# A change to a kernel

A Trainium2 kernel in raw Bass. Each change is traced through the code before it is run; then its result is given, and at the end why.

## The inputs

From the reference program:

~~~python
kernel_name = 'mk_gnn_preln_d2_gnn_r32_376f50'
~~~

The reference program's inputs, by name, type and shape:

~~~text
x: float32 [50000, 128]
src: int32 [25000]
dst: int32 [25000]
edge_attr_64: float32 [25000, 64]
L0_gnn_W_embed: float32 [128, 128]
L0_gnn_a_src: float32 [4, 32]
L0_gnn_a_dst: float32 [4, 32]
L0_gnn_W_lin: float32 [128, 128]
L0_gnn_bias: float32 [128]
L1_gnn_W1: float32 [320, 128]
L1_gnn_b1: float32 [128]
L1_gnn_W2: float32 [128, 128]
L1_gnn_b2: float32 [128]
L1_gnn_Wa: float32 [64, 1]
L1_gnn_ba: float32 [1]
~~~

## The kernel

This version passes the check below. Parts that the changes do not touch are left out, as marked.

~~~python
from contextlib import ExitStack
import concourse.bass as bass
from concourse import mybir
F32 = mybir.dt.float32
BF16 = mybir.dt.bfloat16
I32 = mybir.dt.int32
U8 = mybir.dt.uint8
ALU = mybir.AluOpType
ACT = mybir.ActivationFunctionType
AX_X = mybir.AxisListType.X
P = 128
D = 128
# ... lines 13 to 20 left out
def gnn_program(nc, x, src, dst, bond, w_embed, a_src, a_dst, w_lin, bias0, w1, b1, w2, b2, wa, ba, out):
# ... lines 22 to 26 left out
    ITS = COLS // COLS_PER_IT
# ... lines 28 to 38 left out
    W = 2 * D
# ... lines 40 to 47 left out
    with ctx:
        def sb(name, shape, dt=F32):
            return ctx.enter_context(nc.sbuf_tensor(name, shape, dt))
        def sem(name):
            return ctx.enter_context(nc.semaphore(name))
        ps = [ctx.enter_context(nc.psum_tensor(f"bank{i}", [P, 512], F32)) for i in range(8)]
        G4 = COLS_PER_IT
        HW = D + HEADS
        H = sb("H", [P, COLS * HW])
        H3 = H[:, :].rearrange("p (j w) -> p j w", w=HW)
        Z = H3[:, :, D:HW]
        BD = sb("BD", [P, COLS * BOND])
# ... lines 60 to 134 left out
        def col(j):
            return bass.ds(j * HW, D)
# ... lines 137 to 139 left out
        ld_xn = [sem(f"l0_nodes{u}") for u in range(4)]
        ld_xe = [[sem(f"l0_gathered{u}{c}") for c in range(G4)] for u in range(4)]
# ... lines 142 to 144 left out
        def edge_gathers(pool, it, landed, first=False):
            for c in range(G4):
                if it >= AHEAD + 4:
                    pool.wait_ge(out_taken, G4 * (it - 4) + c + 1)
                for s in range(2):
                    pool.indirect_dma_start(XA[it % 4][:, c, SRC - s, :], None, x,
                                            bass.IndirectOffsetOnAxis(idx0[:, s, c:c + 1] if first else gidx[:, edge(it, c), s:s + 1], 0),
# ... lines 152 to 156 left out
        ld_idx, ld_w, ld_bias, ld_first = sem("ld_idx"), sem("ld_w"), sem("ld_bias"), sem("ld_first")
        def load_first(eng, s, keys):
            eng.dma_start(idx0[:, s, :], bass.AP(tensor=keys.tensor, offset=0, ap=[[COLS, P], [1, G4]])).then_inc(ld_first, 16)
        ix_known, ix_again, ld_again = sem("ix_known"), sem("ix_again"), sem("ld_again")
        pads_set, tri_init, consts, zeroed, wchain = (sem(n) for n in (
            "pads_set", "tri_init", "consts", "zeroed", "wchain"))
        (checked, summed, order_known, ld_all, ranks_ready, rank_copied, rank_go, ranked_out, ld_ranked, lanes_set, counted) = (
            sem(n) for n in ("checked", "summed", "order_known", "ld_all", "ranks_ready", "rank_copied", "rank_go", "ranked_out",
                             "ld_ranked", "lanes_set", "counted"))
        dummy_rows, b_parts = sem("dummy_rows"), sem("b_parts")
        bond_tail, bond_rows, bond_zero, ld_unranked = (sem(n) for n in ("bond_tail", "bond_rows", "bond_zero", "ld_unranked"))
# ... lines 168 to 215 left out
        def setup_gpsimd(pool):
# ... lines 217 to 231 left out
            with pool.If(pool.value_load(unsorted[0:1, 0:1]) > 0):
# ... lines 233 to 236 left out
                with pool.Fori(0, COLS) as j:
                    nc.gpsimd.tensor_copy(rank1[:, :], rank[:, bass.ds(j, 1)]).then_inc(rank_copied, 1)
                    nc.gpsimd.tensor_copy(pair1[:, :], pairs[:, bass.ds(j, 1), :].rearrange("p o s -> p (o s)")).then_inc(rank_copied, 1)
                    nc.gpsimd.tensor_copy(bond1[:, :], H[:, bass.ds(j * BOND, BOND)]).then_inc(rank_copied, 1)
                    pool.wait_ge(rank_copied, 3 * j + 3)
                    pool.sem_inc(rank_go, 1)
                    pool.indirect_dma_start(ranked, bass.IndirectOffsetOnAxis(rank1[:, 0:1], 0), pair1[:, :], None,
                                            bounds_check=lim, oob_is_err=True).then_inc(ranked_out, 16)
                    pool.indirect_dma_start(bonds, bass.IndirectOffsetOnAxis(rank1[:, 0:1], 0), bond1[:, :], None,
                                            bounds_check=lim, oob_is_err=True).then_inc(ranked_out, 16)
                    pool.wait_ge(ranked_out, 32 * j + 32)
                    pool.sem_inc(rank_go, 1)
# ... lines 249 to 256 left out
        def setup_vector(dve):
# ... lines 258 to 298 left out
            with dve.If(dve.value_load(unsorted[0:1, 0:1]) > 0):
# ... lines 300 to 311 left out
                with dve.Fori(0, COLS) as j:
                    k = key0[:, bass.ds(j, 1)]
# ... lines 314 to 319 left out
                    for c in range(NCH):
                        keys = H[:, c * CH * COLS:(c + 1) * CH * COLS]
                        before = ltri[:, P + c * CH:P + (c + 1) * CH].rearrange("p (q o) -> p q o", o=1).to_broadcast([P, CH, COLS])
                        chain_j(nc.vector.scalar_tensor_tensor(hit, keys, k, ltri[:, 0:1].to_broadcast([P, CH * COLS]),
                                                               ALU.is_lt, ALU.mult, accum_out=count[:, c, bass.ds(j, 1)]))
                        chain_j(nc.vector.scalar_tensor_tensor(hit3, keys.rearrange("p (q j) -> p q j", j=COLS), k, before,
                                                               ALU.is_equal, ALU.mult, accum_out=count[:, NCH + c, bass.ds(j, 1)]))
                    chain_j(nc.vector.tensor_scalar(left, lane, lane[:, bass.ds(j, 1)], None, ALU.is_lt))
                    chain_j(nc.vector.scalar_tensor_tensor(hit[:, 0:COLS], key0[:, :], k, left, ALU.is_equal, ALU.mult,
                                                           accum_out=count[:, 2 * NCH, bass.ds(j, 1)]))
# ... lines 330 to 368 left out
        def upto(it, last):
            return not isinstance(it, int) or it <= last
        run = ZD[:, :, :]
        s_shift, s_exp = sem("sm_shifted"), sem("sm_exp")
        BS4 = [BD[:, 4096 + u * 512:4608 + u * 512].rearrange("p (c d) -> p c d", d=D) for u in range(4)]
        ld_b = [sem(f"sc_base{u}") for u in range(4)]
        def cols_of(it):
            return bass.ds(it * G4 * D, G4 * D)
# ... lines 377 to 379 left out
        st_o = [[sem(f"l0_stored{u}{half}") for half in range(2)] for u in range(4)]
        st_b = [sem(f"l0_spilled{u}") for u in range(4)]
        var_ready, std_ready, norm_ready, re_ready, rn_ready = (sem(n) for n in (
            "l0_var", "l0_std", "l0_norm", "l0_edge_rows", "l0_node_rows"))
        t_ready, ts_ready, mm_done, h_taken, out_taken = (sem(n) for n in (
            "l0_transposed", "l0_ts", "l0_products", "l0_h_taken", "l0_out_taken"))
        h1_ready, rows_done = sem("l0_h1"), sem("l0_rows")
        prepared, vchain = sem("l0_prepared"), sem("l0_vchain")
# ... lines 388 to 413 left out
        def rows_sync(sp, flag):
# ... lines 415 to 422 left out
            for it in range(STOP):
# ... lines 424 to 435 left out
                if it < PIECES:
                    n = E // PIECES
                    sp.dma_start(bonds2[bass.ds(flag * (P * COLS) + it * n, n), :].rearrange("e c -> (e c)").rearrange("(a m) -> a m", a=P),
# ... lines 439 to 664 left out
        def rows_scalar(act):
            def take_h(it, g):
                act.wait_ge(mm_done, G4 * it + g + 1)
                nc.scalar.copy(H3[:, edge(it, g):edge(it, g) + 1, :], psA[g % 2][:, 0:HW].unsqueeze(1)).then_inc(h_taken, 1)
# ... lines 669 to 705 left out
                    if g == 0 and it + 1 < STOP:
                        act.wait_ge(norm_ready, it + 2 if ahead(it + 1) else rows_turn(it + 1))
                    if nodes(it - 2):
                        normal_rows(it - 2, g)
                    if g == 3 and ahead(it + 2):
                        root((it + 2) % 4, 0, LN if nodes(it - 1) else 16, it + 3)
                    if g == 3 and it + 2 == ITS:
                        root(ITS % 4, 16, LN, rows_turn(ITS))
                    if g == 1 and edges(it + 1) and not ahead(it + 1):
                        if nodes(it - 1):
                            root((it + 2) % 4, 16, LN, rows_turn(it + 2))
                        root((it + 1) % 4, 0, 16, late_turn(it + 1))
            for n in range(2):
                root(n, 0, 16, n + 1)
            act.wait_ge(norm_ready, 1)
            scale_nodes(0, 0)
            scale_nodes(0, 1)
            for it in range(STOP):
                if it == 2:
                    act.wait_ge(dummy_rows, 16 * 4)
                    act.wait_ge(bond_tail, 16)
                body(it)
            take_h(STOP - 1, G4 - 1)
            nc.scalar.activation(std[:, 0, 0:1], epsc[:, :], ACT.Exp)
            for n in range(2):
                hs = slice(2 * n, 2 * n + 2)
                act.wait_ge(s_shift, n + 1)
                nc.scalar.activation(Z[:, :, hs], Z[:, :, hs], ACT.Exp).then_inc(s_exp, 1)
        def rows_tensor(pe):
            def flip(it, g):
                u = it % 4
                if edges(it):
                    pe.wait_ge(re_ready, edge(it, g) + 1)
                if nodes(it):
                    pe.wait_ge(rn_ready, G4 * it + g + 1)
                if G4 * it + g >= 2:
                    pe.wait_ge(ts_ready, G4 * it + g - 1)
                rows = (OT[u][:, g, 0:D], OT[u][:, g, 2 * D:3 * D], OT[u][:, g, 4 * D:5 * D], XA[u][:, g, SRC, :])
                for q in range(0 if nodes(it) else 2, 4 if edges(it) else 2):
                    last = nc.tensor.transpose(psT[g % 2][:, q * D:(q + 1) * D], rows[q], ident[:, :])
                last.then_inc(t_ready, 1)
            def product(it, g):
                a, b, t = psA[g % 2], psB[g], TS[:, g % 2, :]
                if it:
                    pe.wait_ge(out_taken, G4 * it + g - 3)
                if edges(it) and edge(it, g) >= 2:
                    pe.wait_ge(h_taken, edge(it, g) - 1)
                lo, hi = 0 if nodes(it) else 2 * D, 3 * D + HEADS if edges(it) else 2 * D
                nc.tensor.matmul(b[:, lo:hi], on3[:, :], b3[:, 0, lo:hi], start=True, stop=False, skip_group_check=True)
                pe.wait_ge(ts_ready, G4 * it + g + 1)
                if edges(it):
                    nc.tensor.matmul(a[:, 0:D + HEADS], t[:, SRC * D:(SRC + 1) * D], wes[:, :], start=True, stop=True, skip_group_check=True)
                if nodes(it):
                    for r in range(2):
                        last = nc.tensor.matmul(b[:, r * D:(r + 1) * D], t[:, r * D:(r + 1) * D], wls[:, 0:D],
                                                start=False, stop=r == 1 and not edges(it), skip_group_check=True)
                if edges(it):
                    last = nc.tensor.matmul(b[:, 2 * D:3 * D + HEADS], t[:, DST * D:(DST + 1) * D], wls[:, :],
                                            start=False, stop=True, skip_group_check=True)
                last.then_inc(mm_done, 1)
            flip(0, 0)
            pe.wait_ge(ld_w, 16 * 11)
            pe.wait_ge(b_parts, 1)
            for it in range(STOP):
                for g in range(G4):
                    if g < G4 - 1:
                        flip(it, g + 1)
                    elif it + 1 < STOP:
                        flip(it + 1, 0)
                    product(it, g)
        RO4 = [BD[:, a:a + 1024].rearrange("p (c w) -> p c w", w=W) for a in (3072, 0, 1024, 2048)]
        HR, TAILROW = BD[:, 8192:8448], BD[:, 8448:8576]
        DG = [BD[:, 8704 + u * 512:9216 + u * 512].rearrange("p (c q) -> p c q", q=P) for u in range(4)]
        TW, JOIN = BD[:, 10752:10752 + HW], BD[:, 10884:10884 + D]
        rec = BD[:, 11012:11076].rearrange("p (n c h) -> p n c h", n=4, h=HEADS)
        small = BD[:, 11076:11108].rearrange("p (n h) -> p n h", h=HEADS)
        tot, drop = small[:, 0:2, :], small[:, 2:4, :]
        w_head, w_tail, denom = small[:, 4, :], TW[:, D:HW], small[:, 5, :]
        m_h, m_t = (Nf[:, 512 + n * 256:768 + n * 256] for n in range(2))
        p_h, p_t = (Nf[:, 1024 + n * 256:1280 + n * 256] for n in range(2))
# ... lines 786 to 792 stand in the diff
        sc_diag, sc_dgo, sc_picked, sc_keys, sc_ends, sc_drop, sc_weights, sc_masks, sc_tailw = (sem("sc_" + n) for n in (
            "diagonals", "diag_go", "picked", "keys", "ends", "drop", "weights", "masks", "tail_weighed"))
        sc_lgo = sem("sc_load_go")
        sc_gathers = sem("sc_gather_indices")
        FETCH = 4
        BC4 = [BD[:, 6144 + u * 256:6400 + u * 256] for u in range(4)]
        ld_c = [sem(f"ms_bonds{u}") for u in range(4)]
        def blk(it):
            return it * -1 + (ITS - 1)
        def load_bonds(sp, it, u):
            sp.dma_start(BC4[u], bonds.rearrange("(p j) c -> p (j c)", j=COLS)[:, bass.ds(blk(it) * (G4 * BOND), G4 * BOND)]
# ... lines 804 to 818 stand in the diff
            sp.wait_ge(sc_gathers, 2)
            with nc.allow_non_contiguous_dma(reason="one index per partition"):
                for k in range(len(ROWED)):
                    sp.dma_start(srow[:, k * P:(k + 1) * P], ocol[:, k:k + 1]).then_inc(ld_srow, 16)
            sp.wait_ge(bond_rows, 16 * PIECES)
            sp.wait_ge(bond_tail, 16)
            for n in range(4):
                load_bonds(sp, n, n)
        def sums_vector(dve):
            PRE = 3
            STEPS = 10
            extra = [0]
            def mark(ins):
                ins.then_inc(sc_chain, 1)
            def body(it, u, k):
                before = past(k) or u
                base = PRE + STEPS * it + extra[0]
                more = upto(it, ITS - 2)
                def need(n):
                    dve.wait_ge(sc_chain, base + n)
                par, prev = u % 2, 1 - u % 2
                at = bass.ds(it * G4, G4)
                hv = H3[:, at, 0:D]
                pv = Z[:, at, :].unsqueeze(3).to_broadcast([P, G4, HEADS, HD])
                h3 = hv.rearrange("p c (h d) -> p c h d", d=HD)
                after = bass.ds(it * G4 + G4, G4)
                def step(c):
                    j = it * G4 + c
                    left_of = col(j if isinstance(it, int) and j == 0 else j - 1)
                    mark(nc.vector.scalar_tensor_tensor(H[:, col(j)], H[:, left_of], same[:, bass.ds(j, 1)], H[:, col(j)],
                                                        ALU.mult, ALU.add))
                need(0)
                mark(nc.vector.tensor_tensor(h3, h3, pv, ALU.mult))
                if before:
                    dve.wait_ge(sc_std, it)
                    mark(nc.vector.reciprocal(rstd[:, prev, 0:G4], std[:, prev, 0:G4]))
                else:
                    mark(nc.vector.memset(rstd[:, prev, 0:G4], 0.0))
                need(2)
                step(0)
                if before:
                    mark(nc.vector.tensor_tensor(rstd[:, prev, 0:G4], rstd[:, prev, 0:G4], emask[:, bass.ds(it * G4 - G4, G4)],
                                                 ALU.mult))
                else:
                    mark(nc.vector.memset(nmr[:, prev, 0:G4], 0.0))
                if more:
                    mark(nc.vector.reciprocal(rec[:, par, :, :], run[:, after, :]))
                else:
                    mark(nc.vector.memset(rec[:, par, :, :], 0.0))
                need(5)
                step(1)
                if before:
                    nc.vector.scalar_tensor_tensor(nmr[:, prev, 0:G4], mean_of(prev)[:, 0:G4], -1.0, rstd[:, prev, 0:G4],
                                                   ALU.mult, ALU.mult).then_inc(sc_norm, 1)
                if more:
                    mark(nc.vector.tensor_tensor(rec[:, 2 + par, :, :], rec[:, par, :, :],
                                                 rsrc[:, after].unsqueeze(2).to_broadcast([P, G4, HEADS]), ALU.mult))
                else:
                    mark(nc.vector.memset(rec[:, 2 + par, :, :], 0.0))
                need(7)
                step(2)
                if more:
                    mark(nc.vector.tensor_tensor(Z[:, after, :], Z[:, after, :], rec[:, 2 + par, :, :], ALU.mult))
                else:
                    mark(nc.vector.memset(rec[:, par, :, :], 0.0))
                need(9)
# ... lines 885 to 891 stand in the diff
                need(10)
                nc.vector.tensor_tensor(RO4[u][:, :, D:W], hv, BS4[u], ALU.add).then_inc(sc_x1, 1)
                if before:
                    dve.wait_ge(sc_h1, it)
                    last4 = RO4[(u + 3) % 4]
                    nc.vector.tensor_tensor(last4[:, :, D:W], last4[:, :, D:W], last4[:, :, 0:D], ALU.add).then_inc(sc_rows, 1)
                dve.wait_ge(sc_x1, it + 1)
                for pair in range(2):
                    last = nc.vector.bn_stats(st[:, par, pair, :], RO4[u][:, 2 * pair:2 * pair + 2, D:W].rearrange("p c d -> p d c"))
                last.then_inc(sc_var, 1)
                if it == DOUBLED:
                    nc.vector.tensor_scalar(gsrc, gsrc, 2.0, None, ALU.mult).then_inc(sc_gathers, 1)
                if it == DOUBLED + 2:
                    first = blk(ROWED[-1]) * G4 + LANE
                    dve.wait_ge(sc_gathers, 1)
                    nc.vector.tensor_scalar(ocol[:, ::-1], gidx[:, first::G4 * SPAN, 0][:, 0:len(ROWED)], float(ROWB), None,
                                            ALU.mult).then_inc(sc_gathers, 1)
                if isinstance(it, int) and it == ITS - 4:
                    join_weights(base + STEPS)
                if isinstance(it, int) and it == ITS - 3:
                    weights()
            def join_weights(at):
                n = [at]
                def link(ins):
                    n[0] += 1
                    ins.then_inc(sc_chain, 1)
                    dve.wait_ge(sc_chain, n[0])
                dve.wait_ge(sc_keys, 1)
                keyr = ps[0][:, 0:2 * P]
                nc.vector.scalar_tensor_tensor(tail_mask, keyr[:, P:2 * P], key0[:, 0:1], ltri[:, P:2 * P], ALU.is_equal, ALU.mult)
                nc.vector.scalar_tensor_tensor(carry_mask, keyr[:, 0:P], key0[:, COLS - 1:COLS], utri[:, :], ALU.is_equal, ALU.mult
                                               ).then_inc(sc_masks, 1)
                nc.vector.tensor_scalar(m_h, keyr, key0[:, 0:1], None, ALU.is_equal)
                link(nc.vector.tensor_scalar(m_t, keyr, key0[:, COLS - 1:COLS], None, ALU.is_equal))
                nc.vector.tensor_scalar(p_h, m_h, -1.0, BIG, ALU.add, ALU.mult)
                link(nc.vector.tensor_scalar(p_t, m_t, -1.0, BIG, ALU.add, ALU.mult))
                dve.wait_ge(sc_ends, 1)
                for s, m in enumerate((p_h, p_t)):
                    for half in range(2):
                        last = nc.vector.tensor_tensor(work[:, s, :, half * P:(half + 1) * P],
                                                       ps[1 + half][:, :].rearrange("p (h q) -> p h q", q=P),
                                                       m[:, half * P:(half + 1) * P].unsqueeze(1).to_broadcast([P, HEADS, P]), ALU.add)
                link(last)
                for s in range(2):
                    last = nc.vector.tensor_reduce(tot[:, s, :], work[:, s, :, :], AX_X, ALU.max)
                link(last)
                nc.vector.tensor_tensor(drop[:, 0, :], edge_max[:, 0, :], tot[:, 0, :], ALU.subtract)
                nc.vector.tensor_tensor(drop[:, 1, :], edge_max[:, 1, :], tot[:, 1, :], ALU.subtract).then_inc(sc_drop, 1)
                extra[0] = n[0] - at
            def weights():
                dve.wait_ge(sc_weights, 1)
                nc.vector.tensor_tensor(w_head, drop[:, 0, :], run[:, 0, :], ALU.mult)
                mark(nc.vector.tensor_tensor(w_tail, drop[:, 1, :], run[:, COLS - 1, :], ALU.mult))
                extra[0] += 1
            rows_stored(dve, 3)
            mark(nc.vector.reciprocal(rec[:, 1, :, :], run[:, 0:G4, :]))
            dve.wait_ge(sc_chain, 1)
            mark(nc.vector.tensor_tensor(rec[:, 3, :, :], rec[:, 1, :, :], rsrc[:, 0:G4].unsqueeze(2).to_broadcast([P, G4, HEADS]),
                                         ALU.mult))
            dve.wait_ge(sc_chain, 2)
            mark(nc.vector.tensor_tensor(Z[:, 0:G4, :], Z[:, 0:G4, :], rec[:, 3, :, :], ALU.mult))
            every4(dve, body)
            n = [PRE + STEPS * ITS + extra[0]]
            def link(ins):
                n[0] += 1
                ins.then_inc(sc_chain, 1)
                dve.wait_ge(sc_chain, n[0])
            heads3 = "p (h d) -> p h d"
            def per_head(v):
                return v.unsqueeze(2).to_broadcast([P, HEADS, HD])
            nc.vector.tensor_tensor(TW[:, 0:D].rearrange(heads3, d=HD), H[:, col(COLS - 1)].rearrange(heads3, d=HD),
                                    per_head(w_tail), ALU.mult).then_inc(sc_tailw, 1)
            dve.wait_ge(sc_std, ITS)
            link(nc.vector.reciprocal(rstd[:, 0, 0:G4], std[:, 0, 0:G4]))
            link(nc.vector.tensor_tensor(rstd[:, 0, 0:G4], rstd[:, 0, 0:G4], emask[:, COLS - G4:COLS], ALU.mult))
            nc.vector.scalar_tensor_tensor(nmr[:, 0, 0:G4], mean_of(0)[:, 0:G4], -1.0, rstd[:, 0, 0:G4],
                                           ALU.mult, ALU.mult).then_inc(sc_norm, 1)
            dve.wait_ge(sc_picked, ITS)
            link(nc.vector.tensor_tensor(JOIN.rearrange(heads3, d=HD), ps[5][:, 0:D].rearrange(heads3, d=HD),
                                         per_head(w_head), ALU.mult))
            dve.wait_ge(sc_carry, 1)
            nc.vector.scalar_tensor_tensor(denom, ps[7][:, D:HW], 1e-30, w_head, ALU.max, ALU.add).then_inc(sc_chain, 1)
            n[0] += 1
            link(nc.vector.tensor_tensor(JOIN, ps[7][:, 0:D], JOIN, ALU.add))
            link(nc.vector.reciprocal(denom, denom))
            link(nc.vector.tensor_tensor(JOIN.rearrange(heads3, d=HD), JOIN.rearrange(heads3, d=HD), per_head(denom), ALU.mult))
            link(nc.vector.tensor_tensor(HR[:, D:W], ps[6][:, 0:D], JOIN, ALU.add))
            link(stats(HR[:, D:W], 0))
            moments(link, 1, 0, 1, sc_var)
            dve.wait_ge(sc_h1, ITS)
            nc.vector.tensor_tensor(RO4[0][:, :, D:W], RO4[0][:, :, D:W], RO4[0][:, :, 0:D], ALU.add).then_inc(sc_rows, 1)
            dve.wait_ge(sc_std, ITS + 1)
            link(nc.vector.reciprocal(rstd[:, 1, 0:1], std[:, 1, 0:1]))
            link(nc.vector.tensor_tensor(rstd[:, 1, 0:1], rstd[:, 1, 0:1], hashead[:, :], ALU.mult))
            nc.vector.scalar_tensor_tensor(nmr[:, 1, 0:1], sa[:, 1, 0:1], -0.5, rstd[:, 1, 0:1],
                                           ALU.mult, ALU.mult).then_inc(sc_norm, 1)
            dve.wait_ge(sc_h1, ITS + 1)
            nc.vector.tensor_tensor(HR[:, D:W], HR[:, D:W], HR[:, 0:D], ALU.add).then_inc(sc_rows, 1)
            dve.wait_ge(sc_tail, 1)
            nc.vector.tensor_copy(TAILROW, ps[7][:, 0:D]).then_inc(sc_tailrow, 1)
        def sums_tensor(pe):
            pe.wait_ge(ts_ready, G4 * STOP)
            pe.wait_ge(h_taken, G4 * ITS)
            pe.wait_ge(s_shift, 2)
            for q in range(2):
                last = nc.tensor.transpose(ps[0][:, q * P:(q + 1) * P], key0[:, q * (COLS - 1):q * (COLS - 1) + 1].to_broadcast([P, P]),
                                           ident[:, :])
            last.then_inc(sc_keys, 1)
            for q in range(2):
                for h in range(HEADS):
                    last = nc.tensor.transpose(ps[1 + q][:, h * P:(h + 1) * P], edge_max[:, q, h:h + 1].to_broadcast([P, P]),
                                               ident[:, :])
            last.then_inc(sc_ends, 1)
            def body(it, u, k):
                pe.wait_ge(sc_diag, it + 1)
                pe.wait_ge(sc_x1, it + 1)
                for c in range(G4):
                    first = isinstance(it, int) and it == 0 and c == 0
                    final = isinstance(it, int) and it == ITS - 1 and c == G4 - 1
                    nc.tensor.matmul(ps[6][:, 0:D], DG[u][:, c, :], BS4[u][:, c, :], start=first, stop=final, skip_group_check=True)
                    last = nc.tensor.matmul(ps[5][:, 0:D], DG[u][:, c, :], H[:, col(it * G4 + c)], start=first, stop=final,
                                            skip_group_check=True)
                last.then_inc(sc_picked, 1)
            every4(pe, body)
            pe.wait_ge(sc_tailw, 1)
            nc.tensor.matmul(ps[7][:, 0:HW], carry_mask, TW, start=True, stop=True).then_inc(sc_carry, 1)
            pe.wait_ge(sc_h1, ITS + 1)
            nc.tensor.matmul(ps[7][:, 0:D], tail_mask, HR[:, 0:D], start=True, stop=True).then_inc(sc_tail, 1)
        def sums_scalar(act):
            def root(par, lo, hi, spread):
                nc.scalar.activation(std[:, par, lo:hi], spread, ACT.Sqrt, bias=epsc[:, 0:1], scale=1.0 / D).then_inc(sc_std, 1)
            def diagonals(it, u):
                act.sem_inc(sc_dgo, 1)
# ... lines 1025 to 1030 stand in the diff
                root(par, 0, G4, spread_of(par)[:, 0:G4])
                if upto(it, ITS - 3):
                    if past(k) or u > 1:
                        act.wait_ge(sc_picked, it - 1)
                    diagonals(it + 2, (u + 2) % 4)
                act.wait_ge(sc_norm, it + 1)
                for c in range(G4):
# ... lines 1038 to 1043 stand in the diff
                    nc.scalar.activation(var[:, 0, 0:1], epsc[:, :], ACT.Sqrt)
            rows_stored(act, 2, 3)
# ... lines 1046 to 1051 stand in the diff
            nc.scalar.activation(HR[:, 0:D], HR[:, D:W], ACT.Relu, bias=nmr[:, 1, 0:1], scale=rstd[:, 1, 0:1]).then_inc(sc_h1, 1)
        def sums_gpsimd(pool):
            lim = pool.to_reg(ROWS_OUT - 1)
            rows_stored(pool, 0, 1, 2, 3)
            def body(it, u, k):
                pool.wait_ge(sc_rows, it + 1)
                for c in range(G4):
                    pool.indirect_dma_start(out, bass.IndirectOffsetOnAxis(sidx[:, it * G4 + c:it * G4 + c + 1], 0), RO4[u][:, c, :], None,
                                            bounds_check=lim, oob_is_err=False).then_inc(sc_done[u], 16)
            every4(pool, body)
            pool.wait_ge(sc_rows, ITS + 1)
            pool.indirect_dma_start(out, bass.IndirectOffsetOnAxis(hidx[:, 0:1], 0), HR, None,
                                    bounds_check=lim, oob_is_err=False).then_inc(sc_heads, 16)
            for u in range(4):
                pool.wait_ge(sc_done[u], 16 * G4 * (ITS // 4 + (u == 0)))
            pool.wait_ge(sc_heads, 16)
        XD2 = [BD[:, 7168 + u * 512:7680 + u * 512] for u in range(2)]
        XS4 = [XE[:, u, 2 * v:2 * v + 2, :, :].rearrange("p c s d -> p (c s) d") for u in range(2) for v in range(2)]
        HS, BT, HID, MS = (Nf[:, n * 512:(n + 1) * 512] for n in range(4))
        S2 = [O[:, u, :, :].rearrange("p r d -> p (r d)") for u in range(2)]
        UPD = [BS[:, u, :, :].rearrange("p c d -> p (c d)") for u in range(2)] + [TS[:, u, :] for u in range(2)]
        junk = Rw[:, 0:768]
        cnt, tt, kcol, kdif = (Rw[:, 768 + 4 * n:772 + 4 * n] for n in range(4))
        bprod = Rw[:, 1024:1024 + G4 * BOND]
        HDST = Rw[:, 1280:1280 + G4 * D]
        WIDE = 1
        DOUBLED = 16
        SPREAD = ITS - 3
        S4 = [BD[:, 2048 + n * 2048:4096 + n * 2048] for n in range(2)]
        junk4, upto4 = BD[:, 256:256 + 10 * P], BD[:, 1536:1536 + G4 * P]
        ld_s = [sem(f"ms_gathered{u}") for u in range(4)]
        (ms_keys, ms_bond, ms_flip, ms_hs, ms_bt, ms_hid, ms_hidr, ms_msg, ms_scaled, ms_sum, ms_upd, ms_sgo,
         ms_sx, ms_chain, ms_col, ms_zb, ms_bw, ms_fill, ms_hd, ms_flipd, ms_add) = (sem("ms_" + n) for n in (
            "keys", "bond", "flip", "hs", "bt", "hid", "hidr", "msg", "scaled", "sum", "upd", "sgo",
            "sx", "chain", "col", "zb", "bw", "filled", "hd", "flipped_dst", "add"))
        ms_lgo = sem("ms_load_go")
        ROWED = range(5, ITS - 2, 5)
        LANE = G4 - 1
        SPAN = ROWED.step
        LOADED = 32
        ROWB = 4 * D
        srow = BD[0:1, 9216:9216 + len(ROWED) * P].bitcast(I32)
        ocol = BD[:, 12160:12160 + len(ROWED)].bitcast(I32)
        flat = halves.bitcast(U8).rearrange("n c -> (n c)").rearrange("(o c) -> o c", o=1)
        XR2 = [BD[:, n * D:(n + 1) * D] for n in range(2)]
        ld_srow = sem("ms_row_indices")
        ld_r = [sem(f"ms_rows{n}") for n in range(2)]
        def by_rows(it, c):
            return it in ROWED and c == LANE
        def gathered(it):
            return 16 * sum(not by_rows(n, c) for n in range(it % 4, it + 1, 4) for c in range(G4))
        bK, (bB, bS, bH, bM, bU, bD) = ps[0:2], ps[2:8]
        def messages_sync(sp):
            regs = []
            def fetch_rows(it):
                for k, n in enumerate(ROWED):
                    turn = it - (n - 2 - SPAN)
                    if not 0 <= turn < SPAN:
                        continue
                    if k >= 2 and turn == 0:
                        sp.wait_ge(ms_flip, ROWED[k - 2] + 1)
                    for r in range(P * turn // SPAN, P * (turn + 1) // SPAN):
                        if r % LOADED == 0:
                            regs[:] = [sp.alloc_register(f"row{k}_{r + n}") for n in range(LOADED)]
                            sp.load(regs, srow[:, k * P + r:k * P + r + LOADED])
                        at = sp.snap(regs[r % LOADED], donate=True, min_val=0, max_val=2 * (N - 1) * ROWB)
                        sp.dma_start(XR2[k % 2][r:r + 1, :].bitcast(U8), flat[:, bass.ds(at, ROWB)]).then_inc(ld_r[k % 2], 16)
            sp.wait_ge(ld_srow, 16 * len(ROWED))
            for u in range(4):
                sp.wait_ge(sc_done[u], 16 * G4 * (ITS // 4 + (u == 0)))
            sp.wait_ge(sc_heads, 16)
            def body(it, u, k):
                if upto(it, ITS - 5):
                    sp.wait_ge(ms_bond, it + 1)
                    sp.wait_ge(ms_zb, it + 1)
                    sp.sem_inc(ms_lgo, 1)
                    load_bonds(sp, it + 4, u)
                fetch_rows(it)
            for turn in range(ROWED[0] - 2 - SPAN, 0):
                fetch_rows(turn)
            every4(sp, body)
        def messages_gpsimd(pool):
            def fetch(it, c):
                u, j = it % 4, blk(it) * G4 + c
                pool.indirect_dma_start(XS4[u][:, c, :], None, halves, bass.IndirectOffsetOnAxis(gidx[:, j, 0:1], 0),
                                        bounds_check=None, oob_is_err=False).then_inc(ld_s[u], 16)
            def body(it, u, k):
# ... lines 1139 to 1142 left out
                for part in parts:
                    if it or part[0]:
                        pool.wait_ge(ms_add, 16 * (G4 * it + part[0]))
                    pool.sem_inc(ms_sgo, 1)
                    for c in part:
                        pool.indirect_dma_start(halves, bass.IndirectOffsetOnAxis(sx[:, (u + 1) % 4, c:c + 1], 0),
# ... lines 1149 to 1161 left out
        def messages_vector(dve):
            FILLS = 5
            STEPS = FILLS + 3
            def fill(it, u, base):
# ... lines 1166 to 1173 left out
                    dve.wait_ge(ms_flipd, it - 1)
                xd = XD2[u % 2]
                first = isinstance(it, int) and it == 0
                for c in reversed(range(G4)):
                    j = q * G4 + c
                    if v is not None:
                        dve.wait_ge(ms_chain, v)
                    if first and c == G4 - 1:
                        v = mark(nc.vector.tensor_tensor(H[:, col(j)], TAILROW, H[:, col(j)], ALU.add))
                    else:
                        v = mark(nc.vector.scalar_tensor_tensor(H[:, col(j)], H[:, col(j + 1)], nsame[:, bass.ds(j, 1)], H[:, col(j)],
                                                                ALU.mult, ALU.add))
                    if c < G4 - 1:
                        last = nc.vector.scalar_tensor_tensor(xd[:, (c + 1) * D:(c + 2) * D], HR[:, 0:D], hmask[:, bass.ds(j + 1, 1)],
                                                              H[:, col(j + 1)], ALU.mult, ALU.add)
                dve.wait_ge(ms_chain, v)
                nc.vector.scalar_tensor_tensor(xd[:, 0:D], HR[:, 0:D], hmask[:, bass.ds(q * G4, 1)],
                                               H[:, col(q * G4)], ALU.mult, ALU.add).then_inc(ms_fill, 1)
                return v
            def weigh(it, u, k, base):
                dve.wait_ge(ld_c[u], 16 * (k + 1))
                nc.vector.tensor_tensor(bprod.rearrange("p (c b) -> p c b", b=BOND), BC4[u].rearrange("p (c b) -> p c b", b=BOND),
                                        wabr[:, :].unsqueeze(1).to_broadcast([P, G4, BOND]), ALU.mult).then_inc(ms_chain, 1)
                dve.wait_ge(ms_chain, base + FILLS)
                if not isinstance(it, int) or it > 1:
                    dve.wait_ge(ms_bw, it - 1)
                nc.vector.tensor_reduce(zbc[:, u % 2, :], bprod.rearrange("p (c b) -> p c b", b=BOND), AX_X, ALU.add).then_inc(ms_zb, 1)
            def prepare(it, u, k, base):
                fill(it, u, base)
                weigh(it, u, k, base)
            def wide_keys(it, u):
                for c in range(G4):
                    kc = key1[:, bass.ds(blk(it) * G4 + c, 1)]
                    w = (1 + c) * P
                    nc.vector.tensor_scalar(S4[it % 2][:, c * G4 * P:(c + 1) * G4 * P], bK[u % 2][:, :], kc, None, ALU.is_equal)
                    nc.vector.scalar_tensor_tensor(junk4[:, c * w // 2:c * w // 2 + w], bK[u % 2][:, 0:w], kc, upto4[:, G4 * P - w:],
                                                   ALU.is_equal, ALU.mult, accum_out=cnt[:, c:c + 1])
            def pair_keys(it, u):
                for c in range(G4):
                    kc = key1[:, bass.ds(blk(it) * G4 + c, 1)]
                    p0 = c // 2 * 2 * P
                    nc.vector.tensor_scalar(S2[u % 2][:, c * 2 * P:(c + 1) * 2 * P], bK[u % 2][:, p0:p0 + 2 * P], kc, None, ALU.is_equal)
                    w = (1 + c % 2) * P
                    j0 = c // 2 * 3 * P + c % 2 * P
                    nc.vector.scalar_tensor_tensor(junk[:, j0:j0 + w], bK[u % 2][:, p0:p0 + w], kc, ltri[:, 2 * P - w:2 * P],
                                                   ALU.is_equal, ALU.mult, accum_out=cnt[:, c:c + 1])
            def match(it, u, early, reused, base):
                n = [0]
                def link(ins):
                    n[0] += 1
                    ins.then_inc(ms_chain, 1)
                    dve.wait_ge(ms_chain, base + n[0])
                dve.wait_ge(ms_keys, it + 1)
                if not early:
                    dve.wait_ge(ms_sum, it - 1)
                if it >= WIDE:
                    wide_keys(it, u)
                else:
                    pair_keys(it, u)
                q = blk(it)
                k4 = key1[:, bass.ds(q * G4, G4)]
                link(nc.vector.tensor_tensor(kdif, spare[:, :], k4, ALU.subtract))
                link(nc.vector.tensor_scalar(tt, cnt, 1.0, None, ALU.min))
                link(nc.vector.tensor_tensor(tt, kdif, tt, ALU.mult))
                if reused:
                    dve.wait_ge(ms_add, 16 * G4 * (it - 3))
                else:
                    dve.wait_ge(sc_done[(u + 1) % 4], 16 * G4 * (ITS // 4 + (u == 3)))
                nc.vector.tensor_tensor(sx[:, (u + 1) % 4, :], tt, k4, ALU.add).then_inc(ms_sx, 1)
            def body(it, u, k):
                late = max(0, it - (ITS - 3)) if isinstance(it, int) else 0
                base = STEPS * it + 3 * FILLS + 3 - FILLS * late
                dve.wait_ge(ms_msg, it + 1)
                dve.wait_ge(ms_bw, it + 1)
                for c in range(G4):
                    last = nc.vector.tensor_scalar(MS[:, c * D:(c + 1) * D], bM[:, c * D:(c + 1) * D], bwc[:, u % 2, c:c + 1],
                                                   None, ALU.mult)
                last.then_inc(ms_scaled, 1)
                if upto(it, ITS - 2):
                    match(it + 1, (u + 1) % 4, not (past(k) or u), past(k) or u == 3, base)
# ... lines 1254 to 1261 stand in the diff
                dve.wait_ge(sc_done[u], 16 * G4 * (ITS // 4 + (u == 0)))
            nc.vector.tensor_copy(upto4[:, 0:P], ltri[:, 0:P])
            nc.vector.tensor_copy(upto4[:, P:2 * P], ltri[:, 0:P])
            nc.vector.tensor_copy(upto4[:, 2 * P:4 * P], ltri[:, :])
            match(0, 0, True, False, 3 * FILLS)
            every4(dve, body)
        def messages_scalar(act):
            def columns(it):
                nc.scalar.copy(kcol, key1[:, bass.ds(blk(it) * G4, G4)]).then_inc(ms_col, 1)
            def weight(it, par):
                act.wait_ge(ms_zb, it + 1)
                nc.scalar.activation(bwc[:, par, :], zbc[:, par, :], ACT.Sigmoid, bias=babr[:, 0:1]).then_inc(ms_bw, 1)
            def take_bond(it):
                act.wait_ge(ms_bond, it + 1)
                if past(it):
                    act.wait_ge(ms_hid, it)
                nc.scalar.copy(BT[0:BOND, :], bB[0:BOND, :]).then_inc(ms_bt, 1)
            def take_src(it):
                act.wait_ge(ms_flip, it + 1)
                if past(it):
                    act.wait_ge(ms_hid, it)
                nc.scalar.copy(HS, bS[:, :]).then_inc(ms_hs, 1)
            def take_dst(it):
                act.wait_ge(ms_flipd, it + 1)
                if past(it):
                    act.wait_ge(ms_hid, it)
                nc.scalar.copy(HDST, bD[:, :]).then_inc(ms_hd, 1)
            def take_hidden(it):
                act.wait_ge(ms_hid, it + 1)
                if past(it):
                    act.wait_ge(ms_msg, it)
                nc.scalar.activation(HID, bH[:, :], ACT.Relu, bias=b1c[:, 0:1]).then_inc(ms_hidr, 1)
            def take_sums(it, u, k):
                act.wait_ge(ms_sum, it + 1)
                if past(k):
                    act.wait_ge(ms_add, 16 * G4 * (it - 3))
                nc.scalar.copy(UPD[u], bU[:, :]).then_inc(ms_upd, 1)
            def body(it, u, k):
                if it == 0:
                    act.wait_ge(ms_sum, 1)
                    nc.scalar.copy(UPD[0], bU[:, :]).then_inc(ms_upd, 1)
                    take_bond(1)
                    take_dst(1)
                    take_src(1)
                    act.wait_ge(ms_keys, 2)
                    columns(2)
                if it == ITS - 2:
                    take_sums(it, u, k)
                if upto(it, ITS - 2):
                    take_hidden(it + 1)
                    if past(it):
                        act.wait_ge(ms_scaled, it)
                    weight(it + 1, (u + 1) % 2)
                if it > 0 and it != ITS - 2:
                    take_sums(it, u, k)
                if upto(it, ITS - 3):
                    take_dst(it + 2)
                    take_src(it + 2)
                    take_bond(it + 2)
                if upto(it, ITS - 4):
                    act.wait_ge(ms_keys, it + 3)
                    columns(it + 3)
            columns(0)
            weight(0, 0)
            take_dst(0)
            take_bond(0)
            act.wait_ge(ms_keys, 1)
            columns(1)
            take_src(0)
            take_hidden(0)
            every4(act, body)
        def messages_tensor(pe):
            def keys(it, u, k):
                pe.wait_ge(ms_col, it + 1)
                pe.wait_ge(ld_c[u % 4], 16 * (k + 1))
                if past(it):
                    pe.wait_ge(ms_bt, it)
                if not isinstance(it, int) or it > 1:
                    pe.wait_ge(ms_sx, it - 1)
                for c in range(G4):
# ... lines 1342 to 1384 left out
            def body(it, u, k):
# ... lines 1386 to 1396 left out
                if upto(it, ITS - 2):
# ... lines 1398 to 1403 left out
                if upto(it, ITS - 4):
# ... lines 1405 to 1478 left out
~~~

## The check

Each version is built for the chip and then run in the instruction-level simulator with its race detector on. The run must end, and the outputs must be finite and agree with the reference within bounds. A version can fail by a data race, a semaphore race, a deadlock, NaN or inf, wrong values, a read of memory that it has not written, or a refusal by the build. The simulator fills memory that was never written with NaN and refuses most reads of bytes that still belong to an earlier tile.

## Change 1, to the kernel above

~~~diff
--- before.py
+++ after.py
@@ -786,7 +786,7 @@
         carry_mask, tail_mask = Nf[:, 1536:1664], Nf[:, 1664:1792]
         work = Xf.rearrange("p (s h q) -> p s h q", s=2, q=256)
         sc_done = [sem(f"sc_done{u}") for u in range(4)]
-        st_h = [sem(f"sc_kept{u}") for u in range(4)]
+        sc_kept = sem("sc_kept")
         (sc_x1, sc_var, sc_std, sc_norm, sc_h1, sc_rows, sc_chain, sc_carry, sc_heads, sc_tail, sc_tailrow) = (
             sem("sc_" + n) for n in ("x1", "var", "std", "norm", "h1", "rows", "chain", "carry", "heads",
                                      "tail", "tail_row"))
@@ -804,15 +804,10 @@
                          ).then_inc(ld_c[u], 16)
         def sums_sync(sp):
             def body(it, u, k):
-                sp.wait_ge(sc_h1, it + 1)
-                sp.wait_ge(sc_picked, it + 1)
-                sp.sem_inc(sc_lgo, 1)
-                if upto(it, ITS - 2):
-                    sp.wait_ge(sc_x1, it + 2)
-                else:
-                    sp.wait_ge(sc_tailw, 1)
-                sp.dma_start(H3[:, bass.ds(it * G4, G4), 0:D], RO4[u][:, :, 0:D]).then_inc(st_h[u], 16)
                 if upto(it, ITS - 5):
+                    sp.wait_ge(sc_x1, it + 1)
+                    sp.wait_ge(sc_picked, it + 1)
+                    sp.sem_inc(sc_lgo, 1)
                     load_base(sp, it + 4, u)
             every4(sp, body)
             sp.wait_ge(sc_rows, ITS + 1)
@@ -885,7 +880,6 @@
                 step(3)
                 if past(k):
                     dve.wait_ge(sc_done[u], 16 * G4 * k)
-                    dve.wait_ge(st_h[u], 16 * k)
                 dve.wait_ge(ld_b[u], 16 * (k + 1))
                 if isinstance(it, int) and it < 2:
                     rows_stored(dve, *((1,), (0, 2))[it])
@@ -1025,6 +1019,10 @@
                 for c in range(G4):
                     last = nc.scalar.activation(DG[u][:, c, :], ident[:, :], ACT.Copy, scale=hend[:, bass.ds(it * G4 + c, 1)])
                 last.then_inc(sc_diag, 1)
+            def keep(it):
+                act.wait_ge(sc_h1, it + 1)
+                act.wait_ge(sc_picked, it + 1)
+                nc.scalar.copy(H3[:, it * G4:it * G4 + G4, 0:D], RO4[it % 4][:, :, 0:D]).then_inc(sc_kept, 1)
             def body(it, u, k):
                 par = u % 2
                 act.wait_ge(sc_var, it + 1)
@@ -1038,6 +1036,8 @@
                     last = nc.scalar.activation(RO4[u][:, c, 0:D], RO4[u][:, c, D:W], ACT.Relu, bias=nmr[:, par, c:c + 1],
                                                 scale=rstd[:, par, c:c + 1])
                 last.then_inc(sc_h1, 1)
+                if it:
+                    keep(it - 1)
                 if isinstance(it, int) and it == ITS - 4:
                     act.wait_ge(sc_drop, 1)
                     nc.scalar.activation(drop, drop, ACT.Exp).then_inc(sc_weights, 1)
@@ -1046,6 +1046,8 @@
             for n in range(2):
                 diagonals(n, n)
             every4(act, body)
+            act.wait_ge(sc_tailw, 1)
+            keep(ITS - 1)
             act.wait_ge(sc_var, ITS + 1)
             root(1, 0, 1, var[:, 1, 0:1])
             act.wait_ge(sc_norm, ITS + 1)
@@ -1254,8 +1256,7 @@
                 if upto(it, ITS - 4):
                     prepare(it + 3, (u + 3) % 4, k + (u >= 1), base + 3)
             dve.wait_ge(sc_tailrow, 1)
-            for u in range(4):
-                dve.wait_ge(st_h[u], 16 * (ITS // 4 + (u == 0)))
+            dve.wait_ge(sc_kept, ITS)
             for n in range(3):
                 prepare(n, n, 0, FILLS * n)
             for u in range(4):
~~~

### Trace

1. The hunks in order.
 - Semaphores: the four `st_h[u]` become one `sc_kept`.
 - `sums_sync` body: the DMA from `RO4[u][:, :, 0:D]` into H goes, with its waits on `sc_h1`, `sc_x1` (it+2) and `sc_tailw`. What remains is `sc_x1` it+1, `sc_picked` it+1, `sc_lgo` and `load_base`, only up to ITS-5.
 - `sums_vector` body: the wait on `st_h[u]` before the write of `RO4[u]` goes.
 - `sums_scalar`: `keep(it)` is new. It is called as `keep(it - 1)` after the h1 activations, and as `keep(ITS - 1)` after the loop behind `sc_tailw`.
 - `messages_vector`: four `st_h` waits become `sc_kept >= ITS`.

2. Is `it` a Python int in `RO4[it % 4]`? A register value could not index a list. The same `every4` drives the messages bodies, where `match` runs `if it >= WIDE` and `S4[it % 2]`, and `fetch_rows` runs `if not 0 <= turn < SPAN` and a Python `range`. Those need ints, so `every4` unrolls. `if it:` is then a plain test, and blocks 0 to ITS-2 are kept in bodies 1 to ITS-1, with ITS-1 kept afterwards. That makes ITS increments, which agrees with `dve.wait_ge(sc_kept, ITS)`.

3. Operands. The output is `H3[:, 4*it:4*it+4, 0:D]`, [128, 4, 128] with row step HW. The input is `RO4[..][:, :, 0:D]`, [128, 4, 128] with row step W. Both are fp32 SBUF at partition 0, and a plain copy is ScalarE work. `0:D` leaves the Z columns `D:HW` alone, so no Z or `run` byte is written.

4. Does `keep(it-1)` read finished Relu results? They were written in the body before, and `act.wait_ge(sc_h1, it)` covers the last activation. For `keep(0)` in body 1 the wait is `sc_h1 >= 1`, which body 0 supplies. The four activations finish in order on ScalarE's strict FIFO, and the increment is on the last one.

5. Does `keep(it-1)` overwrite H values still needed on VectorE? Block it-1 is read by its own steps, by `RO4 = hv + BS4`, and, as the left neighbour, by `step(0)` of block it. Trip it=1: `step(0)` reads col 3. ACT body 1 begins with `act.wait_ge(sc_var, 2)`. VectorE raises that after `dve.wait_ge(sc_x1, 2)`, itself behind `need(10)`, so the chain marks of `step(0)` have landed. ACT then waits for `sc_norm >= 2`, raised in VectorE body 2. VectorE is by then at columns 7 and up, while keep(0) writes columns 0 to 3. A middle trip, it=9: keep(8) writes columns 32 to 35, and VectorE body 10 reads from column 39. The ranges are disjoint. The old `sc_x1 >= it+2` condition is thus replaced by `sc_var`.

6. The last block. Column COLS-1 is read into TW with `.then_inc(sc_tailw, 1)`, and `act.wait_ge(sc_tailw, 1)` precedes `keep(ITS-1)`. Its steps and x1 are behind `sc_var >= ITS` in ACT body ITS-1. This access closes.

7. TensorE reads `H[:, col(it*G4+c)]` in the ps[5] matmul. For block b, `last.then_inc(sc_picked, 1)` sits on the final such matmul and takes the value b+1; `keep(b)` waits for b+1. Matmuls complete in program order by the Trainium skill's TensorE page, so all four columns are consumed.

8. Who overwrites `RO4[u][:, :, 0:D]` after the copy's read? With `st_h` gone from VectorE, its x1 write goes to `D:W`, disjoint from `0:D`. The `0:D` half is written by ACT body it+4, behind keep(it) with three intervening bodies; before it, keep(it+2) waits for `sc_h1` it+3, raised by a Relu issued after keep(it)'s copy. VectorE's `last4` add and the Pool scatter only read that half. The Pool scatter's read of it is still guarded by `dve.wait_ge(sc_done[u], 16 * G4 * k)` ahead of x1, and ACT follows x1 through `sc_var`.

9. The messages phase reuses these bytes. `XR2` is BD 0:256, inside RO4[1], filled by sync DMAs. The sync engine has passed `sp.wait_ge(sc_rows, ITS + 1)`. That increment follows VectorE's `dve.wait_ge(sc_h1, ITS + 1)`, which comes from the HR activation placed after every keep on ACT. Strict FIFO puts the RO4[1] read of keep(ITS-4) well before it. `junk4`, `upto4` and `S4` are written by VectorE after `sc_kept >= ITS`.

10. Base loads. `load_base(it+4)` refills BS4[u]. Readers are VectorE x1 (`sc_x1 >= it+1`) and the ps[6] matmul, which precedes the ps[5] one carrying `sc_picked`. Both are waited for, so dropping `sc_h1` loses no reader of BS4. Could the faster load meet another wait on `ld_b[u]`? VectorE waits for `16*(k+1)` before x1 and the next load is issued after x1, so one load per semaphore is in flight. The body of `load_base` is left out.

11. After its loop, sync may arrive earlier, since bodies ITS-4 to ITS-1 have no waits. It next meets `sc_rows >= ITS+1`. `srow` at BD 9216 overlaps DG[1] onward; VectorE passed `dve.wait_ge(sc_picked, ITS)` before that increment, so the DG reads are over. The BC4 loads at 6144 to 7168 lie outside BS4 (4096 to 6144) and RO4 (0 to 4096).

12. Can the new ACT waits form a cycle? In body it, `sc_picked >= it` needs TensorE body it-1, which needs `sc_diag >= it` and `sc_x1 >= it`. Diagonals for it-1 were issued in ACT body it-3 or the prologue, and x1 precedes `sc_var`. At it=ITS-4, keep(ITS-5) stands before the wait on `sc_drop`, and nothing behind `sc_picked` waits for `sc_weights`. At the end, `sc_tailw` is raised before VectorE's wait on `sc_std`, and its operand `w_tail` was made in body ITS-3. VectorE's later `sc_picked >= ITS` and `sc_carry` do not depend on keep(ITS-1). No cycle forms.

13. The reader in messages: `fill` reads H columns and adds TAILROW. `dve.wait_ge(sc_kept, ITS)` stands before the first `prepare`. The increments all come from ACT in order, so ITS means every block has landed. `H` gets the same value, h1 before the residual add, as the removed DMA moved. Whether left-out lines name `st_h` or read H elsewhere cannot be seen.

14. Weighing. Nothing printed is left unordered. The riskiest new access is ACT's write of block it-1 against VectorE's `step(0)` read of its last column, closed by `act.wait_ge(sc_var, it + 1)`; for the last block it is `act.wait_ge(sc_tailw, 1)`. The residual risk is in the lines left out. The forecast is a pass.

Verdict before the run: it passes the check (chance of passing: 89 in 100).

### Result

The version passed the check. It also gave the right result on a Trainium2 chip.

## Why change 1 passed

A near version failed with a data race:

~~~text
RaceCondition: Single-core race (core 0)
READ(BD) without proper synchronization with prior op WRITE(BD) which is Activation instruction #1749, but this READ is only synchronized with Activation instructions through #1748.
Prior Instruction I-5181 : ACT Activation wait:S[sc_norm]>=49 out=[dt.float32@BD_set+3072:[[12544, 128], [1, 128]]] in=[dt.float32@BD_set+3200:[[12544, 128], [1, 128]], dt.float32@nmr_set:[[96, 128], [1, 1]], dt.float32@rstd_set:[[96, 128], [1, 1]], 0] func=ActivationFunctionType.Relu 
[cut]
~~~

From that version to this one:

~~~diff
--- before.py
+++ after.py
@@ -1021,4 +1021,5 @@
                 last.then_inc(sc_diag, 1)
             def keep(it):
+                act.wait_ge(sc_h1, it + 1)
                 act.wait_ge(sc_picked, it + 1)
                 nc.scalar.copy(H3[:, it * G4:it * G4 + G4, 0:D], RO4[it % 4][:, :, 0:D]).then_inc(sc_kept, 1)
~~~

`keep` copies `RO4[it % 4][:, :, 0:D]`, which the four Relu activations wrote on the same engine. The wait `act.wait_ge(sc_h1, it + 1)` holds it back until the last of them, which carries `.then_inc(sc_h1, 1)`, has completed.

The near version lacks only that wait. Its message names the prior write: a Relu into BD+3072, which is `RO4[0]`, after `sc_norm>=49`, so block 48. BD rows hold 12544 = `COLS * BOND`; BOND is 64 and G4 is 4, so COLS is 196 and ITS is 49. Block 48 is therefore the last. The reader is cut from the message; it is likely the copy of `keep(ITS - 1)`.

Earlier keeps are also covered indirectly. ACT body `it` waits `sc_var` it+1, which VectorE raises after `dve.wait_ge(sc_h1, it)`. The last keep has only `sc_tailw` and `sc_picked`, and neither follows the last block's `sc_h1`, so there the direct wait is the sole protection.

The deciding rule, that issue order on ACT does not order a read behind its own engine's write, comes from the message. The Trainium skill's VectorE page agrees for a ScalarE accumulator output used as `scale`. The near version's behaviour on a chip: not run.

The trace in hindsight. The forecast was right. Step 4 decided it by quoting the `sc_h1` wait, but it ran only `keep(0)`. The one place where that wait is indispensable, `keep(ITS-1)`, was not tried, and steps 6 and 14 gave it only the H-side order through `sc_tailw`. Step 8 is false in "three intervening bodies": `keep(it)` stands in body it+1 and the next write in body it+4, so two bodies, it+2 and it+3, lie between. Step 2 inferred the left-out `every4`, step 10 rested on the left-out `load_base`, and step 13 left open unseen `st_h` uses; the pass settles that the build and simulator met no trouble there.

To carry over. When a copy moves from a DMA queue onto the engine that produced its source, check for a wait on the producer's completion semaphore, and test the last trip separately, where no later body's waits supply that order indirectly.
